# A change to a kernel

A Trainium2 kernel in Tile for eight cores. Each change is traced through the code before it is run; then its result is given, and at the end why.

## The inputs

From the reference program:

~~~python
kernel_name = 'mk_seq_preln_d1_jaxref_r8_30e4da'
_drawn_inputs = setup_float32
def setup_float32(seed: int=0):
    np.random.seed(seed)
    _w = jnp.asarray
    def _L0_attn_setup():
        import math
        import jax, jax.numpy as jnp
        import numpy as np
        N_EMBD = 128
        N_HEAD = 16
        HEAD_DIM = N_EMBD // N_HEAD
        key = jax.random.key(0)
        k1, k2, k3, k4, k5 = jax.random.split(key, 5)
        B, T, C = (1, 512, N_EMBD)
        s = 1.0 / math.sqrt(C)
        return {'x': jax.random.normal(k1, (B, T, C), dtype=jnp.float32), 'w_qkv': jax.random.normal(k2, (C, 3 * C), dtype=jnp.float32) * s, 'b_qkv': jnp.zeros((3 * C,), dtype=jnp.float32), 'w_proj': jax.random.normal(k3, (C, C), dtype=jnp.float32) * s, 'b_proj': jnp.zeros((C,), dtype=jnp.float32)}
    _L0_attn_in = _L0_attn_setup()
    def _L0_ffn_setup():
        import jax, jax.numpy as jnp
        import numpy as np
        B, S, D, H, E = (4, 256, 128, 512, 8)
        THRESHOLD = 0.5
        key = jax.random.key(0)
        ks = jax.random.split(key, 7)
        s_in = 1.0 / np.sqrt(D)
        s_h = 1.0 / np.sqrt(H)
        return {'x': jax.random.normal(ks[0], (B, S, D), dtype=jnp.float32), 'Wg': jax.random.uniform(ks[1], (D, E), jnp.float32, -s_in, s_in), 'bg': jax.random.uniform(ks[2], (E,), jnp.float32, -s_in, s_in), 'W1': jax.random.uniform(ks[3], (E, D, H), jnp.float32, -s_in, s_in), 'b1': jax.random.uniform(ks[4], (E, H), jnp.float32, -s_in, s_in), 'W2': jax.random.uniform(ks[5], (E, H, D), jnp.float32, -s_h, s_h), 'b2': jax.random.uniform(ks[6], (E, D), jnp.float32, -s_h, s_h)}
    _L0_ffn_in = _L0_ffn_setup()
    _d = {'L0_attn_x': _L0_attn_in['x'], 'L0_attn_w_qkv': _L0_attn_in['w_qkv'], 'L0_attn_b_qkv': _L0_attn_in['b_qkv'], 'L0_attn_w_proj': _L0_attn_in['w_proj'], 'L0_attn_b_proj': _L0_attn_in['b_proj'], 'L0_ffn_Wg': _L0_ffn_in['Wg'], 'L0_ffn_bg': _L0_ffn_in['bg'], 'L0_ffn_W1': _L0_ffn_in['W1'], 'L0_ffn_b1': _L0_ffn_in['b1'], 'L0_ffn_W2': _L0_ffn_in['W2'], 'L0_ffn_b2': _L0_ffn_in['b2']}
    _x0 = _d['L0_attn_x']
    _d['L0_attn_x'] = jax.random.normal(jax.random.fold_in(jax.random.key(0), 1), (8, 512, 128), dtype=_x0.dtype)
    del _x0
    return _d
def setup_float32(seed=0):
    import zlib
    import numpy as np
    out = dict(_drawn_inputs(seed))
    spreads = {'L0_attn_b_qkv': (0.0, 0.1), 'L0_attn_b_proj': (0.0, 0.1)}
    factors = {}
    for name, (base, spread) in spreads.items():
        noise = np.random.default_rng([zlib.crc32(name.encode()), seed]).standard_normal(out[name].shape)
        drawn = base * np.exp(spread * noise) if base else spread * noise
        out[name] = jnp.asarray(drawn.astype(out[name].dtype))
    for name, factor in factors.items():
        out[name] = (out[name] * factor).astype(out[name].dtype)
    return out
def setup_inputs():
    return {k: jnp.asarray(v).astype(jnp.bfloat16) for k, v in setup_float32(0).items()}
~~~

## The kernel

This version passes the check below.

~~~python
import concourse.bass as bass
import concourse.tile as tile
from concourse import mybir
FP32 = mybir.dt.float32
BF16 = mybir.dt.bfloat16
ALU = mybir.AluOpType
ACT = mybir.ActivationFunctionType
GROUPS = [list(range(8))]
EPS = 1e-5
SCALE = 8.0 ** -0.5
def input_shard_spec():
    return {"L0_attn_x": (("core_a", "core_b", "hbm"), None, None)}
def kernel(tc, ins, outs):
    nc = tc.nc
    out = outs[0][:, :, :]
    x_in = ins["L0_attn_x"][0, :, :]
    w_qkv = ins["L0_attn_w_qkv"]
    b_qkv = ins["L0_attn_b_qkv"][:]
    w_proj = ins["L0_attn_w_proj"]
    b_proj = ins["L0_attn_b_proj"][:]
    Wg, bg = ins["L0_ffn_Wg"][:, :], ins["L0_ffn_bg"][:]
    W1, b1 = ins["L0_ffn_W1"][:, :, :], ins["L0_ffn_b1"][:, :]
    W2, b2 = ins["L0_ffn_W2"][:, :, :], ins["L0_ffn_b2"][:, :]
    with (
        tc.sbuf_pool(name="const", bufs=1) as cp,
        tc.sbuf_pool(name="work", bufs=2) as wp,
        tc.psum_pool(name="ps", bufs=1) as pp,
    ):
        xs = cp.tile([128, 4, 128], BF16, name="xs")
        xv = x_in.rearrange("(b p) c -> p b c", p=128)
        nc.sync.dma_start(out=xs[:, 0:1], in_=xv[:, 0:1])
        nc.sync.dma_start(out=xs[:, 1:4], in_=xv[:, 1:4])
        wr = cp.tile([128, 384], BF16, name="wr")
        rb = cp.tile([128, 384], BF16, name="rb")
        nc.gpsimd.memset(rb[0:1], 0.0)
        nc.scalar.dma_start(out=wr[1:128], in_=w_qkv[1:128, :])
        nc.scalar.dma_start(out=rb[1:128], in_=w_qkv[0:1, :].to_broadcast([127, 384]))
        nc.scalar.dma_start(out=wr[0:1], in_=b_qkv.unsqueeze(0))
        bpb = cp.tile([128, 128], BF16, name="bpb")
        nc.sync.dma_start(out=bpb[:], in_=b_proj.unsqueeze(0).to_broadcast([128, 128]))
        wproj = cp.tile([128, 128], BF16, name="wproj")
        nc.sync.dma_start(out=wproj[:], in_=w_proj[:, :])
        wgr = cp.tile([128, 8], BF16, name="wgr")
        rbg = cp.tile([128, 8], BF16, name="rbg")
        nc.gpsimd.memset(rbg[0:1], 0.0)
        nc.sync.dma_start(out=wgr[1:128], in_=Wg[1:128, :])
        nc.sync.dma_start(out=rbg[1:128], in_=Wg[0:1, :].to_broadcast([127, 8]))
        nc.sync.dma_start(out=wgr[0:1], in_=bg.unsqueeze(0))
        w1r = cp.tile([128, 8, 512], BF16, name="w1r")
        rb1 = cp.tile([128, 8, 512], BF16, name="rb1")
        nc.gpsimd.memset(rb1[0:1], 0.0)
        W1v = W1.rearrange("e d h -> d e h")
        nc.sync.dma_start(out=w1r[1:128], in_=W1v[1:128])
        nc.sync.dma_start(out=rb1[1:128], in_=W1v[0:1].to_broadcast([127, 8, 512]))
        nc.sync.dma_start(out=w1r[0:1], in_=b1.unsqueeze(0))
        w2 = cp.tile([128, 8, 4, 128], BF16, name="w2")
        nc.sync.dma_start(out=w2[:], in_=W2.rearrange("e (p c) d -> p e c d", c=4))
        b2p = cp.tile([128, 1024], BF16, name="b2p")
        nc.gpsimd.memset(b2p[:], 0.0)
        nc.sync.dma_start(out=b2p[0:1], in_=b2.rearrange("e d -> (e d)").unsqueeze(0))
        ident = cp.tile([128, 128], BF16, name="ident")
        nc.gpsimd.memset(ident[:], 0.0)
        nc.gpsimd.affine_select(out=ident[:], in_=ident[:], compare_op=ALU.not_equal, fill=1.0,
                                base=0, pattern=[[-1, 128]], channel_multiplier=1)
        e0 = cp.tile([128, 128], BF16, name="e0")
        nc.gpsimd.memset(e0[:], 0.0)
        nc.gpsimd.memset(e0[0:1], 1.0)
        mhalf = cp.tile([128, 4], FP32, name="mhalf")
        nc.gpsimd.memset(mhalf[:], -0.5)
        dummy = cp.tile([128, 1], FP32, name="dummy")
        nc.scalar.activation(out=dummy[:], in_=mhalf[:, 0:1], func=ACT.Exp)
        wq = cp.tile([128, 4, 4, 32], BF16, name="wq")
        wk = cp.tile([128, 4, 4, 32], BF16, name="wk")
        wv = cp.tile([128, 16, 9], BF16, name="wv")
        nc.gpsimd.memset(wq[:], 0.0)
        nc.gpsimd.memset(wk[:], 0.0)
        nc.gpsimd.memset(wv[:], 0.0)
        def wview(t, lo):
            return t[:, lo:lo + 128].rearrange("p (g i d) -> p g i d", g=4, i=4)
        nc.vector.tensor_tensor(out=wq[:, :, :, 0:8], in0=wview(wr, 0), in1=wview(rb, 0), op=ALU.subtract)
        nc.vector.tensor_tensor(out=wk[:, :, :, 0:8], in0=wview(wr, 128), in1=wview(rb, 128), op=ALU.subtract)
        vv = lambda t: t[:, 256:384].rearrange("p (h d) -> p h d", d=8)
        nc.vector.tensor_tensor(out=wv[:, :, 0:8], in0=vv(wr), in1=vv(rb), op=ALU.subtract)
        nc.vector.memset(wv[0:1, :, 8:9], 1.0)
        wg = cp.tile([128, 8], BF16, name="wg")
        nc.gpsimd.tensor_tensor(out=wg[:], in0=wgr[:], in1=rbg[:], op=ALU.subtract)
        w1 = cp.tile([128, 8, 4, 128], BF16, name="w1")
        for e in range(8):
            nc.gpsimd.tensor_tensor(out=w1[:, e].rearrange("p c j -> p j c"), in0=w1r[:, e].rearrange("p (j c) -> p j c", c=4),
                                    in1=rb1[:, e].rearrange("p (j c) -> p j c", c=4), op=ALU.subtract)
        xn = cp.tile([128, 4, 128], BF16, name="xn")
        nc.gpsimd.memset(xn[:, :, 0:1], 1.0)
        xb = cp.tile([128, 4, 128], FP32, name="xb")
        xnT = cp.tile([128, 4, 128], BF16, name="xnT")
        qT = cp.tile([128, 4, 4, 128], BF16, name="qT")
        kT = cp.tile([128, 4, 4, 128], BF16, name="kT")
        V = cp.tile([128, 4, 16, 9], BF16, name="V")
        def layernorm(src, dst, tag):
            st = wp.tile([128, 6], FP32, name="st", tag="st" + tag)
            mv = wp.tile([128, 2], FP32, name="mv", tag="mv" + tag)
            rs = wp.tile([128, 1], FP32, name="rs", tag="rs" + tag)
            nc.vector.bn_stats(out=st[:], in_=src)
            nc.vector.bn_aggr(out=mv[:], in_=st[:])
            nc.gpsimd.tensor_scalar(out=rs[:], in0=mv[:, 1:2], scalar1=EPS, scalar2=None, op0=ALU.add)
            nc.gpsimd.tensor_tensor(out=rs[:], in0=rs[:], in1=mhalf[:, 0:1], op=ALU.pow)
            nc.vector.tensor_scalar(out=dst, in0=src[:, 1:128], scalar1=mv[:, 0:1], scalar2=rs[:],
                                    op0=ALU.subtract, op1=ALU.mult)
        for b in range(4):
            layernorm(xs[:, b], xn[:, b, 1:128], "1")
            pt = pp.tile([128, 128], BF16, name="pt", tag="m")
            nc.tensor.transpose(pt[:], xn[:, b], ident[:])
            nc.scalar.copy(out=xnT[:, b], in_=pt[:])
            pq = pp.tile([128, 512], FP32, name="pq", tag="h", bufs=2)
            for g in range(4):
                nc.tensor.matmul(pq[:, g * 128:(g + 1) * 128], wq[:, g].rearrange("p i r -> p (i r)"), xnT[:, b], start=True, stop=True)
            nc.vector.tensor_copy(out=qT[:, b], in_=pq[:].rearrange("p (g t) -> p g t", g=4))
            pk = pp.tile([128, 512], FP32, name="pk", tag="h", bufs=2)
            for g in range(4):
                nc.tensor.matmul(pk[:, g * 128:(g + 1) * 128], wk[:, g].rearrange("p i r -> p (i r)"), xnT[:, b], start=True, stop=True)
            nc.scalar.copy(out=kT[:, b], in_=pk[:].rearrange("p (g t) -> p g t", g=4))
            pv = pp.tile([128, 144], FP32, name="pv", tag="m")
            nc.tensor.matmul(pv[:], xnT[:, b], wv[:].rearrange("p h d -> p (h d)"), start=True, stop=True)
            nc.vector.tensor_copy(out=V[:, b].rearrange("p h d -> p (h d)"), in_=pv[:])
        nc.gpsimd.tensor_tensor(out=xb[:], in0=xs[:], in1=bpb[:].unsqueeze(1).to_broadcast([128, 4, 128]), op=ALU.add)
        mine = cp.tile([128, 4, 128], BF16, name="mine")
        x1s = cp.tile([128, 4, 128], FP32, name="x1s")
        xn2 = cp.tile([128, 4, 128], BF16, name="xn2")
        nc.gpsimd.memset(xn2[:, :, 0:1], 1.0)
        def attention(qb):
            po = pp.tile([128, 16, 9], FP32, name="po", tag="o")
            for n, kb in enumerate(range(qb, -1, -1)):
                P = wp.tile([128, 4, 4, 128], BF16, name="P", tag="P", bufs=3)
                for i in range(4):
                    S = pp.tile([128, 4, 128], FP32, name="S", tag="S", bufs=3)
                    for g in range(4):
                        nc.tensor.matmul(S[:, g], kT[32 * i:32 * i + 32, kb, g], qT[32 * i:32 * i + 32, qb, g],
                                         start=True, stop=True)
                    nc.scalar.activation(out=P[:, i], in_=S[:], func=ACT.Exp, scale=SCALE)
                    if kb == qb:
                        nc.gpsimd.affine_select(out=P[:, i], in_=P[:, i], compare_op=ALU.is_ge, fill=0.0, base=0,
                                                pattern=[[0, 4], [1, 128]], channel_multiplier=-1)
                for i in range(4):
                    for g in range(4):
                        h = 4 * g + i
                        nc.tensor.matmul(po[:, h], P[:, i, g], V[:, kb, h], start=(n == 0 and i == 0 and g == 0),
                                         stop=(n == qb), skip_group_check=True)
            rec = wp.tile([128, 16, 1], FP32, name="rec")
            nc.vector.reciprocal(rec[:], po[:, :, 8:9])
            at = wp.tile([128, 16, 8], BF16, name="at")
            nc.vector.tensor_tensor(out=at[:], in0=po[:, :, 0:8], in1=rec[:].to_broadcast([128, 16, 8]), op=ALU.mult)
            return at
        def ffn(qb, at, act_experts):
            pt = pp.tile([128, 128], BF16, name="pt", tag="m")
            nc.tensor.transpose(pt[:], at[:].rearrange("p h d -> p (h d)"), ident[:])
            aT = wp.tile([128, 128], BF16, name="aT")
            nc.vector.tensor_copy(out=aT[:], in_=pt[:])
            pj = pp.tile([128, 128], FP32, name="pj", tag="m")
            nc.tensor.matmul(pj[:], aT[:], wproj[:], start=True, stop=True)
            nc.vector.tensor_tensor(out=x1s[:, qb], in0=pj[:], in1=xb[:, qb], op=ALU.add)
            layernorm(x1s[:, qb], xn2[:, qb, 1:128], "2")
            pt2 = pp.tile([128, 128], BF16, name="pt2", tag="m")
            nc.tensor.transpose(pt2[:], xn2[:, qb], ident[:])
            xT = wp.tile([128, 128], BF16, name="xT")
            nc.vector.tensor_copy(out=xT[:], in_=pt2[:])
            pg = pp.tile([128, 8], FP32, name="pg", tag="m")
            nc.tensor.matmul(pg[:], xT[:], wg[:], start=True, stop=True)
            th = wp.tile([128, 8], FP32, name="th")
            nc.scalar.activation(out=th[:], in_=pg[:], func=ACT.Tanh, scale=0.5)
            pr = wp.tile([128, 8], FP32, name="pr")
            nc.vector.tensor_scalar(out=pr[:], in0=th[:], scalar1=0.5, scalar2=0.5, op0=ALU.mult, op1=ALU.add)
            wt = wp.tile([128, 8], FP32, name="wt")
            nc.vector.scalar_tensor_tensor(out=wt[:], in0=pr[:], scalar=0.5, in1=pr[:], op0=ALU.is_gt, op1=ALU.mult)
            acc = wp.tile([128, 128], FP32, name="acc")
            for half in range(2):
                y = pp.tile([128, 4, 128], FP32, name="y", tag="y")
                nc.tensor.matmul(y[:].rearrange("p e d -> p (e d)"), e0[:], b2p[:, half * 512:(half + 1) * 512],
                                 start=True, stop=False, skip_group_check=True)
                for j in range(4):
                    e = half * 4 + j
                    hp = pp.tile([128, 4, 128], FP32, name="hp", tag="h", bufs=2)
                    for c in range(4):
                        nc.tensor.matmul(hp[:, c], w1[:, e, c], xT[:], start=True, stop=True)
                    hT = wp.tile([128, 4, 128], BF16, name="hT", bufs=3)
                    if e in act_experts:
                        nc.scalar.activation(out=hT[:], in_=hp[:], func=ACT.Relu)
                    else:
                        nc.vector.tensor_scalar_max(hT[:], hp[:], 0.0)
                    for c in range(4):
                        nc.tensor.matmul(y[:, j], hT[:, c], w2[:, e, c], start=False, stop=(c == 3), skip_group_check=True)
                for j in range(4):
                    e = half * 4 + j
                    last = e == 7
                    nc.vector.scalar_tensor_tensor(out=mine[:, qb] if last else acc[:], in0=y[:, j], scalar=wt[:, e:e + 1],
                                                   in1=x1s[:, qb] if e == 0 else acc[:], op0=ALU.mult, op1=ALU.add)
        ats = {}
        for qb in range(4):
            ats[qb] = attention(qb)
            if qb > 0:
                ffn(qb - 1, ats[qb - 1], (1, 4, 6))
        ffn(3, ats[3], (1, 3, 5, 7))
        every = cp.tile([128, 8, 512], BF16, name="every")
        with tc.collective(replica_groups=GROUPS, shared_outs=[every[:]], sems=1) as cc:
            (recv,) = cc.sems
            inc = cc.remote_dma_broadcast_einops(every[:], mine[:].rearrange("p b c -> p (b c)"), remote_sem=recv,
                                                 repeat="R p f -> S p R f")
            cc.wait_inc(recv, inc, acquire=[every[:]])
        ov = out.rearrange("r (b p) c -> p r b c", p=128)
        for r in range(8):
            nc.sync.dma_start(out=ov[:, r], in_=every[:, r].rearrange("p (b c) -> p b c", b=4))
~~~

## The check

Each version is built for the chip and then run in the instruction-level simulator with its race detector on. The run must end, and the outputs must be finite and agree with the reference within bounds. A version can fail by a data race, a semaphore race, a deadlock, NaN or inf, wrong values, a read of memory that it has not written, or a refusal by the build. The simulator fills memory that was never written with NaN and refuses most reads of bytes that still belong to an earlier tile. Tile gives a tile its slot at its first write; tiles of one tag take their slots in the order in which the code first writes them, while other ready work may be reordered; a deadlock over slots is found when the kernel is built. The race detector takes semaphore waits and drains, with what follows from them, as order. Queue order serves between TensorE's matmuls and transposes, except in the row-tile case below; on another engine it does not order a compute instruction's write after an earlier compute instruction's read, whatever the distance. It also counts as data races, when nothing orders them, two engines on one PSUM bank and 32-partition quadrant, reads included; two matmuls from different row tiles of one tiling mode into one bank and quadrant; and two Pool instructions in which different Q7 cores both read or both write the same 16 partitions, the cores being counted from each operand's start partition. A wait on an engine's compute instruction covers its earlier compute instructions. Most reads of SBUF or PSUM bytes last written under another tensor's name are refused, padding included.

## Change 1, to the kernel above

~~~diff
--- before.py
+++ after.py
@@ -3,8 +3,10 @@
 from concourse import mybir
 FP32 = mybir.dt.float32
 BF16 = mybir.dt.bfloat16
+U32 = mybir.dt.uint32
 ALU = mybir.AluOpType
 ACT = mybir.ActivationFunctionType
+ENG = mybir.EngineType
 GROUPS = [list(range(8))]
 EPS = 1e-5
 SCALE = 8.0 ** -0.5
@@ -25,179 +27,352 @@
         tc.sbuf_pool(name="const", bufs=1) as cp,
         tc.sbuf_pool(name="work", bufs=2) as wp,
         tc.psum_pool(name="ps", bufs=1) as pp,
+        tc.manual_schedule(engines={ENG.PE, ENG.Activation, ENG.DVE, ENG.Pool, ENG.SP}),
     ):
+        V_, G_, A_, P_ = nc.vector, nc.gpsimd, nc.scalar, nc.tensor
         xs = cp.tile([128, 4, 128], BF16, name="xs")
-        xv = x_in.rearrange("(b p) c -> p b c", p=128)
-        nc.sync.dma_start(out=xs[:, 0:1], in_=xv[:, 0:1])
-        nc.sync.dma_start(out=xs[:, 1:4], in_=xv[:, 1:4])
         wr = cp.tile([128, 384], BF16, name="wr")
         rb = cp.tile([128, 384], BF16, name="rb")
-        nc.gpsimd.memset(rb[0:1], 0.0)
-        nc.scalar.dma_start(out=wr[1:128], in_=w_qkv[1:128, :])
-        nc.scalar.dma_start(out=rb[1:128], in_=w_qkv[0:1, :].to_broadcast([127, 384]))
-        nc.scalar.dma_start(out=wr[0:1], in_=b_qkv.unsqueeze(0))
         bpb = cp.tile([128, 128], BF16, name="bpb")
-        nc.sync.dma_start(out=bpb[:], in_=b_proj.unsqueeze(0).to_broadcast([128, 128]))
         wproj = cp.tile([128, 128], BF16, name="wproj")
-        nc.sync.dma_start(out=wproj[:], in_=w_proj[:, :])
-        wgr = cp.tile([128, 8], BF16, name="wgr")
-        rbg = cp.tile([128, 8], BF16, name="rbg")
-        nc.gpsimd.memset(rbg[0:1], 0.0)
-        nc.sync.dma_start(out=wgr[1:128], in_=Wg[1:128, :])
-        nc.sync.dma_start(out=rbg[1:128], in_=Wg[0:1, :].to_broadcast([127, 8]))
-        nc.sync.dma_start(out=wgr[0:1], in_=bg.unsqueeze(0))
+        wg = cp.tile([128, 8], BF16, name="wg")
+        wg0 = cp.tile([128, 8], BF16, name="wg0")
         w1r = cp.tile([128, 8, 512], BF16, name="w1r")
         rb1 = cp.tile([128, 8, 512], BF16, name="rb1")
-        nc.gpsimd.memset(rb1[0:1], 0.0)
-        W1v = W1.rearrange("e d h -> d e h")
-        nc.sync.dma_start(out=w1r[1:128], in_=W1v[1:128])
-        nc.sync.dma_start(out=rb1[1:128], in_=W1v[0:1].to_broadcast([127, 8, 512]))
-        nc.sync.dma_start(out=w1r[0:1], in_=b1.unsqueeze(0))
         w2 = cp.tile([128, 8, 4, 128], BF16, name="w2")
-        nc.sync.dma_start(out=w2[:], in_=W2.rearrange("e (p c) d -> p e c d", c=4))
-        b2p = cp.tile([128, 1024], BF16, name="b2p")
-        nc.gpsimd.memset(b2p[:], 0.0)
-        nc.sync.dma_start(out=b2p[0:1], in_=b2.rearrange("e d -> (e d)").unsqueeze(0))
+        b2s = cp.tile([8, 128], BF16, name="b2s")
+        zt = cp.tile([8, 512], BF16, name="zt")
+        mhalf = cp.tile([128, 4], FP32, name="mhalf")
+        dummy = cp.tile([128, 1], FP32, name="dummy")
         ident = cp.tile([128, 128], BF16, name="ident")
-        nc.gpsimd.memset(ident[:], 0.0)
-        nc.gpsimd.affine_select(out=ident[:], in_=ident[:], compare_op=ALU.not_equal, fill=1.0,
-                                base=0, pattern=[[-1, 128]], channel_multiplier=1)
-        e0 = cp.tile([128, 128], BF16, name="e0")
-        nc.gpsimd.memset(e0[:], 0.0)
-        nc.gpsimd.memset(e0[0:1], 1.0)
-        mhalf = cp.tile([128, 4], FP32, name="mhalf")
-        nc.gpsimd.memset(mhalf[:], -0.5)
-        dummy = cp.tile([128, 1], FP32, name="dummy")
-        nc.scalar.activation(out=dummy[:], in_=mhalf[:, 0:1], func=ACT.Exp)
         wq = cp.tile([128, 4, 4, 32], BF16, name="wq")
         wk = cp.tile([128, 4, 4, 32], BF16, name="wk")
         wv = cp.tile([128, 16, 9], BF16, name="wv")
-        nc.gpsimd.memset(wq[:], 0.0)
-        nc.gpsimd.memset(wk[:], 0.0)
-        nc.gpsimd.memset(wv[:], 0.0)
+        w1 = cp.tile([128, 8, 512], BF16, name="w1")
+        xn = cp.tile([128, 4, 128], BF16, name="xn")
+        xb = cp.tile([128, 4, 128], FP32, name="xb")
+        xnT = [cp.tile([128, 128], BF16, name=f"xnT{b}") for b in range(4)]
+        qT = [cp.tile([128, 4, 128], BF16, name=f"qT{b}") for b in range(4)]
+        kT = [cp.tile([128, 4, 128], BF16, name=f"kT{b}") for b in range(4)]
+        V = [cp.tile([128, 16, 9], BF16, name=f"V{b}") for b in range(4)]
+        PT = {(qb, kb): cp.tile([128, 4, 4, 128], BF16, name=f"P{qb}{kb}") for qb in range(4) for kb in range(qb + 1)}
+        at = [cp.tile([128, 16, 8], BF16, name=f"at{b}") for b in range(4)]
+        x1s = [cp.tile([128, 128], FP32, name=f"x1s{b}") for b in range(4)]
+        xn2 = [cp.tile([128, 128], BF16, name=f"xn2{b}") for b in range(4)]
+        xT = [cp.tile([128, 128], BF16, name=f"xT{b}") for b in range(4)]
+        wt = [cp.tile([128, 8], BF16, name=f"wt{b}") for b in range(4)]
+        wT = [cp.tile([8, 128], BF16, name=f"wT{b}") for b in range(4)]
+        wB = [cp.tile([128, 8, 128], BF16, name=f"wB{b}") for b in range(4)]
+        mine = cp.tile([128, 4, 128], BF16, name="mine")
+        xv = x_in.rearrange("(b p) c -> p b c", p=128)
+        W1v = W1.rearrange("e d h -> d e h")
+        W2v = W2.rearrange("e (p c) d -> p e c d", c=4)
+        sy = nc.sync
+        sy.dma_start(out=xs[:, 0:1], in_=xv[:, 0:1])
+        A_.dma_start(out=wr[1:128], in_=w_qkv[1:128, :])
+        sy.dma_start(out=rb[1:128], in_=w_qkv[0:1, :].to_broadcast([127, 384]))
+        A_.dma_start(out=wr[0:1], in_=b_qkv.unsqueeze(0))
+        sy.dma_start(out=xs[:, 1:4], in_=xv[:, 1:4])
+        sy.dma_start(out=bpb[:], in_=b_proj.unsqueeze(0).to_broadcast([128, 128]))
+        sy.dma_start(out=wproj[:], in_=w_proj[:, :])
+        sy.dma_start(out=w1r[0:1], in_=b1.unsqueeze(0))
+        sy.dma_start(out=w1r[1:128, 0:4], in_=W1v[1:128, 0:4])
+        sy.dma_start(out=rb1[1:128, 0:4], in_=W1v[0:1, 0:4].to_broadcast([127, 4, 512]))
+        sy.dma_start(out=wg[1:128], in_=Wg[1:128, :])
+        sy.dma_start(out=wg[0:1], in_=bg.unsqueeze(0))
+        sy.dma_start(out=wg0[:], in_=Wg[0:1, :].to_broadcast([128, 8]))
+        V_.memset(zt[:].bitcast(U32), 0)
+        sy.dma_start(out=rb1[0:1], in_=zt[:])
+        sy.dma_start(out=w2[:, 0:4], in_=W2v[:, 0:4])
+        sy.dma_start(out=w1r[1:128, 4:8], in_=W1v[1:128, 4:8])
+        sy.dma_start(out=rb1[1:128, 4:8], in_=W1v[0:1, 4:8].to_broadcast([127, 4, 512]))
+        sy.dma_start(out=b2s[:], in_=b2[:, :])
+        sy.dma_start(out=w2[:, 4:8], in_=W2v[:, 4:8])
+        V_.memset(wq[:].bitcast(U32), 0)
+        V_.memset(wk[:].bitcast(U32), 0)
+        V_.memset(wv[:], 0.0)
+        V_.memset(wv[0:1, :, 8:9], 1.0)
+        V_.memset(rb[0:1].bitcast(U32), 0)
+        G_.memset(mhalf[:], -0.5)
+        A_.activation(out=dummy[:], in_=mhalf[:, 0:1], func=ACT.Exp)
+        G_.memset(ident[:], 0.0)
+        G_.affine_select(out=ident[:], in_=ident[:], compare_op=ALU.not_equal, fill=1.0,
+                         base=0, pattern=[[-1, 128]], channel_multiplier=1)
+        G_.memset(xn[:, :, 0:1], 1.0)
+        class Sched:
+            LAT = {"PE": {"PE": 0.0, "ACT": 0.19, "DVE": 0.19, "Pool": 0.2},
+                   "ACT": {"PE": 0.17, "ACT": 0.13, "DVE": 0.16, "Pool": 0.18},
+                   "DVE": {"PE": 0.17, "ACT": 0.17, "DVE": 0.13, "Pool": 0.17},
+                   "Pool": {"PE": 0.17, "ACT": 0.17, "DVE": 0.1, "Pool": 0.1}}
+            def __init__(self):
+                self.ops = {}
+                self.banks = {"S": 1, "h": 2, "y": 1, "m": 1}
+            def add(self, name, eng, dur, deps, fn, take=None, give=None, at=0.0, prio=0.0, mode=0):
+                assert name not in self.ops, name
+                self.ops[name] = dict(name=name, eng=eng, dur=dur, deps=deps, fn=fn, take=take, give=give, at=at, prio=prio, mode=mode)
+            def run(self, free):
+                ops = self.ops
+                rank = {}
+                users = {n: [] for n in ops}
+                for n, o in ops.items():
+                    for d in o["deps"]:
+                        users[d].append(n)
+                def height(n):
+                    if n not in rank:
+                        o = ops[n]
+                        rank[n] = o["dur"] + max([self.LAT[o["eng"]][ops[u]["eng"]] + height(u) for u in users[n]], default=0.0)
+                    return rank[n]
+                for n in ops:
+                    height(n)
+                end, order, left = {}, [], dict(ops)
+                slots = {t: [0.0] * k for t, k in self.banks.items()}
+                held = {}
+                mode = 0
+                while left:
+                    best = None
+                    for n, o in left.items():
+                        if any(d not in end for d in o["deps"]):
+                            continue
+                        if o["take"] and not slots[o["take"][0]]:
+                            continue
+                        t = max([free[o["eng"]], o["at"]] + [end[d] + self.LAT[ops[d]["eng"]][o["eng"]] for d in o["deps"]])
+                        if o["take"]:
+                            t = max(t, min(slots[o["take"][0]]))
+                        if o["eng"] == "PE" and o["mode"] != mode:
+                            t += 0.1
+                        key = (round(t, 3), -(rank[n] + o["prio"]), n)
+                        if best is None or key < best[0]:
+                            best = (key, n, t)
+                    assert best, ("stuck", list(left))
+                    _, n, t = best
+                    o = left.pop(n)
+                    e = t + o["dur"]
+                    end[n] = e
+                    free[o["eng"]] = e
+                    if o["eng"] == "PE":
+                        mode = o["mode"]
+                    if o["take"]:
+                        tag, key = o["take"]
+                        slots[tag].remove(min(slots[tag]))
+                        held[tag, key] = True
+                    if o["give"]:
+                        held.pop(o["give"])
+                        slots[o["give"][0]].append(e + 0.17)
+                    order.append((t, n))
+                self.order, self.end = order, end
+                return [ops[n]["fn"] for _, n in sorted(order, key=lambda z: z[0])]
+        s = Sched()
+        add = s.add
+        T = {}
+        def tile_ps(key, shape, dt, tag, bufs=1):
+            T[key] = pp.tile(shape, dt, name=key[0], tag=tag, bufs=bufs)
+            return T[key]
+        def tile_sb(key, shape, dt, bufs=4):
+            T[key] = wp.tile(shape, dt, name=key[0], tag=key[0], bufs=bufs)
+            return T[key]
+        COL = 0.066
+        COLD = 0.107
+        st = cp.tile([128, 4, 6], FP32, name="st")
+        mv = cp.tile([128, 4, 2], FP32, name="mv")
+        rs1 = cp.tile([128, 4], FP32, name="rs1")
         def wview(t, lo):
             return t[:, lo:lo + 128].rearrange("p (g i d) -> p g i d", g=4, i=4)
-        nc.vector.tensor_tensor(out=wq[:, :, :, 0:8], in0=wview(wr, 0), in1=wview(rb, 0), op=ALU.subtract)
-        nc.vector.tensor_tensor(out=wk[:, :, :, 0:8], in0=wview(wr, 128), in1=wview(rb, 128), op=ALU.subtract)
-        vv = lambda t: t[:, 256:384].rearrange("p (h d) -> p h d", d=8)
-        nc.vector.tensor_tensor(out=wv[:, :, 0:8], in0=vv(wr), in1=vv(rb), op=ALU.subtract)
-        nc.vector.memset(wv[0:1, :, 8:9], 1.0)
-        wg = cp.tile([128, 8], BF16, name="wg")
-        nc.gpsimd.tensor_tensor(out=wg[:], in0=wgr[:], in1=rbg[:], op=ALU.subtract)
-        w1 = cp.tile([128, 8, 4, 128], BF16, name="w1")
+        def vview(t):
+            return t[:, 256:384].rearrange("p (h d) -> p h d", d=8)
+        WARR, X0, X1 = 3.6, 2.2, 4.0
+        add("wq", "DVE", 0.135, [], lambda: V_.tensor_tensor(out=wq[:, :, :, 0:8], in0=wview(wr, 0), in1=wview(rb, 0), op=ALU.subtract), at=WARR, prio=50)
+        add("wk", "DVE", 0.135, [], lambda: V_.tensor_tensor(out=wk[:, :, :, 0:8], in0=wview(wr, 128), in1=wview(rb, 128), op=ALU.subtract), at=WARR, prio=49)
+        add("wv", "DVE", 0.135, [], lambda: V_.tensor_tensor(out=wv[:, :, 0:8], in0=vview(wr), in1=vview(rb), op=ALU.subtract), at=WARR)
+        add("xb", "Pool", 1.1, [], lambda: G_.tensor_tensor(out=xb[:], in0=xs[:], in1=bpb[:].unsqueeze(1).to_broadcast([128, 4, 128]), op=ALU.add), at=8.0)
+        def rstd(rs, var):
+            G_.tensor_scalar(out=rs, in0=var, scalar1=EPS, scalar2=None, op0=ALU.add)
+            G_.tensor_tensor(out=rs, in0=rs, in1=mhalf[:, 0:rs.shape[-1]], op=ALU.pow)
+        def ln1(bs, at):
+            def stats(b):
+                return lambda: V_.bn_stats(out=st[:, b], in_=xs[:, b])
+            def aggr(b):
+                return lambda: V_.bn_aggr(out=mv[:, b], in_=st[:, b])
+            for b in bs:
+                add(f"bn{b}", "DVE", 0.2, [], stats(b), at=at)
+                add(f"ag{b}", "DVE", 0.075, [f"bn{b}"], aggr(b))
+            lo, hi = bs[0], bs[-1] + 1
+            add(f"rs{lo}", "Pool", 0.8, [f"ag{b}" for b in bs],
+                lambda: rstd(rs1[:, lo:hi], mv[:, lo:hi, 1:2].rearrange("p b o -> p (b o)")))
+        ln1([0], X0)
+        ln1([1, 2, 3], X1)
+        def qkv(b):
+            c = 0.107
+            src = f"rs{min(b, 1)}"
+            add(f"nm{b}", "DVE", 0.22, [src], lambda: V_.tensor_scalar(
+                out=xn[:, b, 1:128], in0=xs[:, b, 1:128], scalar1=mv[:, b, 0:1], scalar2=rs1[:, b:b + 1], op0=ALU.subtract, op1=ALU.mult))
+            add(f"t{b}", "PE", c, [f"nm{b}"], lambda: P_.transpose(tile_ps(("pt", b), [128, 128], BF16, "m")[:], xn[:, b], ident[:]), take=("m", f"t{b}"))
+            if b == 0:
+                add(f"xt{b}", "ACT", 0.158, [f"t{b}"], lambda: A_.copy(out=xnT[b][:], in_=T["pt", b][:]), give=("m", f"t{b}"))
+            else:
+                add(f"xt{b}", "DVE", 0.131, [f"t{b}"], lambda: V_.tensor_copy(out=xnT[b][:], in_=T["pt", b][:]), give=("m", f"t{b}"))
+            def mm(w, key):
+                def go():
+                    p = tile_ps((key, b), [128, 4, 128], FP32, "h", 2)
+                    for g in range(4):
+                        P_.matmul(p[:, g], w[:, g].rearrange("p i r -> p (i r)"), xnT[b][:], start=True, stop=True)
+                return go
+            add(f"q{b}", "PE", 4 * c, [f"xt{b}", "wq"], mm(wq, "pq"), take=("h", f"q{b}"))
+            add(f"k{b}", "PE", 4 * c, [f"xt{b}", "wk"], mm(wk, "pk"), take=("h", f"k{b}"))
+            add(f"qe{b}", "DVE", 0.6, [f"q{b}"], lambda: V_.tensor_copy(out=qT[b][:], in_=T["pq", b][:]), give=("h", f"q{b}"))
+            if b in (0, 3):
+                add(f"ke{b}", "ACT", 0.48, [f"k{b}"], lambda: A_.copy(out=kT[b][:], in_=T["pk", b][:]), give=("h", f"k{b}"))
+            else:
+                add(f"ke{b}", "DVE", 0.6, [f"k{b}"], lambda: V_.tensor_copy(out=kT[b][:], in_=T["pk", b][:]), give=("h", f"k{b}"))
+            add(f"v{b}", "PE", 0.12, [f"xt{b}", "wv"], lambda: P_.matmul(
+                tile_ps(("pv", b), [128, 144], FP32, "y")[:], xnT[b][:], wv[:].rearrange("p h d -> p (h d)"), start=True, stop=True), take=("y", f"v{b}"))
+            add(f"ve{b}", "DVE", 0.215, [f"v{b}"], lambda: V_.tensor_copy(
+                out=V[b][:].rearrange("p h d -> p (h d)"), in_=T["pv", b][:]), give=("y", f"v{b}"))
+        for b in range(4):
+            qkv(b)
+        def attn(qb, kb):
+            u = f"{qb}{kb}"
+            P = PT[qb, kb]
+            def mm():
+                S = tile_ps(("S", qb, kb), [128, 4, 4, 128], FP32, "S")
+                for g in range(4):
+                    for i in range(4):
+                        P_.matmul(S[:, i, g], kT[kb][32 * i:32 * i + 32, g], qT[qb][32 * i:32 * i + 32, g], start=True, stop=True)
+            def ex(i):
+                return lambda: A_.activation(out=P[:, i:i + 2], in_=T["S", qb, kb][:, i:i + 2], func=ACT.Exp, scale=SCALE)
+            def mask(i):
+                return lambda: G_.affine_select(out=P[:, i:i + 2], in_=P[:, i:i + 2], compare_op=ALU.is_ge, fill=0.0, base=0,
+                                                pattern=[[0, 8], [1, 128]], channel_multiplier=-1)
+            prev = f"{qb}{kb + 1}" if kb < qb else (f"{qb - 1}0" if qb else None)
+            add("s" + u, "PE", 0.35, [f"qe{qb}", f"ke{kb}"] + (["eb" + prev] if prev else []), mm, take=("S", u), mode=1)
+            add("ea" + u, "ACT", 0.904, ["s" + u], ex(0))
+            add("eb" + u, "ACT", 0.904, ["s" + u, "ea" + u], ex(2), give=("S", u))
+            if kb == qb:
+                add("ma" + u, "Pool", 1.033, ["ea" + u], mask(0))
+                add("mb" + u, "Pool", 1.033, ["eb" + u], mask(2))
+        def pvs(qb):
+            kbs = list(range(qb, -1, -1))
+            parts = [kbs] if qb == 0 else [kbs[:-1], kbs[-1:]]
+            def go(part, first, last):
+                def f():
+                    po = tile_ps(("po", qb), [128, 16, 9], FP32, "m") if first else T["po", qb]
+                    for n, kb in enumerate(part):
+                        for i in range(4):
+                            for g in range(4):
+                                h = 4 * g + i
+                                P_.matmul(po[:, h], PT[qb, kb][:, i, g], V[kb][:, h], start=(first and n == 0 and i == 0 and g == 0),
+                                          stop=(last and kb == 0), skip_group_check=True)
+                return f
+            for k, part in enumerate(parts):
+                deps = [f"ve{kb}" for kb in part] + [f"eb{qb}{kb}" for kb in part]
+                if qb in part:
+                    deps += [f"ma{qb}{qb}", f"mb{qb}{qb}"]
+                if k == 0 and qb:
+                    deps.append(f"wbe{qb - 1}1")
+                if k == 1:
+                    deps.append(f"pv{qb}0")
+                add(f"pv{qb}{k}", "PE", 0.43 * len(part), deps, go(part, k == 0, k == len(parts) - 1),
+                    take=("m", f"o{qb}") if k == 0 else None)
+            add(f"rec{qb}", "DVE", 0.165, [f"pv{qb}{len(parts) - 1}"], lambda: V_.reciprocal(
+                tile_sb(("rec", qb), [128, 16, 1], FP32)[:], T["po", qb][:, :, 8:9]))
+            add(f"at{qb}", "DVE", 0.2, [f"rec{qb}"], lambda: V_.tensor_tensor(
+                out=at[qb][:], in0=T["po", qb][:, :, 0:8], in1=T["rec", qb][:].to_broadcast([128, 16, 8]), op=ALU.mult), give=("m", f"o{qb}"))
+        def prologue(qb):
+            add(f"ta{qb}", "PE", COL, [f"at{qb}"], lambda: P_.transpose(
+                tile_ps(("pa", qb), [128, 128], BF16, "m")[:], at[qb][:].rearrange("p h d -> p (h d)"), ident[:]), take=("m", f"ta{qb}"))
+            add(f"ate{qb}", "DVE", 0.131, [f"ta{qb}"], lambda: V_.tensor_copy(
+                out=tile_sb(("aT", qb), [128, 128], BF16)[:], in_=T["pa", qb][:]), give=("m", f"ta{qb}"))
+            add(f"pj{qb}", "PE", COL, [f"ate{qb}"], lambda: P_.matmul(
+                tile_ps(("pj", qb), [128, 128], FP32, "m")[:], T["aT", qb][:], wproj[:], start=True, stop=True), take=("m", f"pj{qb}"))
+            add(f"x1{qb}", "DVE", 0.2, [f"pj{qb}", "xb"], lambda: V_.tensor_tensor(
+                out=x1s[qb][:], in0=T["pj", qb][:], in1=xb[:, qb], op=ALU.add), give=("m", f"pj{qb}"))
+            add(f"bs{qb}", "DVE", 0.2, [f"x1{qb}"], lambda: V_.bn_stats(out=tile_sb(("st2", qb), [128, 6], FP32)[:], in_=x1s[qb][:]))
+            add(f"ba{qb}", "DVE", 0.075, [f"bs{qb}"], lambda: V_.bn_aggr(out=tile_sb(("mv2", qb), [128, 2], FP32)[:], in_=T["st2", qb][:]))
+            add(f"rs2{qb}", "Pool", 0.78, [f"ba{qb}"], lambda: rstd(tile_sb(("rs2", qb), [128, 1], FP32)[:], T["mv2", qb][:, 1:2]), prio=20)
+            add(f"c0{qb}", "Pool", 0.34, [f"rs2{qb}"], lambda: G_.tensor_scalar(
+                out=tile_sb(("c0", qb), [128, 1], FP32)[:], in0=x1s[qb][:, 0:1], scalar1=T["mv2", qb][:, 0:1], scalar2=T["rs2", qb][:],
+                op0=ALU.subtract, op1=ALU.mult))
+            add(f"n2{qb}", "DVE", 0.256, [f"rs2{qb}"], lambda: V_.tensor_scalar(
+                out=xn2[qb][:, 1:128], in0=x1s[qb][:, 1:128], scalar1=T["mv2", qb][:, 0:1], scalar2=T["rs2", qb][:], op0=ALU.subtract, op1=ALU.mult))
+            add(f"tb{qb}", "PE", COL, [f"n2{qb}"], lambda: P_.transpose(
+                tile_ps(("px", qb), [128, 128], BF16, "m")[:], xn2[qb][:], ident[:]), take=("m", f"tb{qb}"))
+            add(f"xT{qb}", "DVE", 0.131, [f"tb{qb}"], lambda: V_.tensor_copy(out=xT[qb][:], in_=T["px", qb][:]), give=("m", f"tb{qb}"))
+            add(f"pg{qb}", "PE", 0.02, [f"xT{qb}"], lambda: P_.matmul(
+                tile_ps(("pg", qb), [128, 8], FP32, "m")[:], xT[qb][:], wg[:], start=True, stop=True), take=("m", f"pg{qb}"))
+            add(f"z{qb}", "DVE", 0.138, [f"pg{qb}", f"c0{qb}"], lambda: V_.scalar_tensor_tensor(
+                out=tile_sb(("z", qb), [128, 8], FP32)[:], in0=wg0[:], scalar=T["c0", qb][:], in1=T["pg", qb][:], op0=ALU.mult, op1=ALU.add),
+                give=("m", f"pg{qb}"))
+            add(f"th{qb}", "ACT", 0.1, [f"z{qb}"], lambda: A_.activation(
+                out=tile_sb(("th", qb), [128, 8], FP32)[:], in_=T["z", qb][:], func=ACT.Tanh, scale=0.5), prio=20)
+            add(f"pr{qb}", "DVE", 0.07, [f"th{qb}"], lambda: V_.tensor_scalar(
+                out=tile_sb(("pr", qb), [128, 8], FP32)[:], in0=T["th", qb][:], scalar1=0.5, scalar2=0.5, op0=ALU.mult, op1=ALU.add))
+            add(f"wt{qb}", "DVE", 0.08, [f"pr{qb}"], lambda: V_.scalar_tensor_tensor(
+                out=wt[qb][:], in0=T["pr", qb][:], scalar=0.5, in1=T["pr", qb][:], op0=ALU.is_gt, op1=ALU.mult))
+            for half in range(2):
+                def bc(half=half):
+                    p = tile_ps(("pw", qb, half), [128, 4, 128], FP32, "m")
+                    for j in range(4):
+                        e = 4 * half + j
+                        P_.matmul(p[:, j], wt[qb][:, e:e + 1].to_broadcast([128, 128]), ident[:], start=True, stop=True)
+                add(f"wb{qb}{half}", "PE", 4 * COL, [f"wt{qb}"], bc, take=("m", f"wb{qb}{half}"))
+                eng = "ACT" if half == 0 else "DVE"
+                def ev(half=half, eng=eng):
+                    o = wB[qb][:, 4 * half:4 * half + 4]
+                    if eng == "ACT":
+                        A_.copy(out=o, in_=T["pw", qb, half][:])
+                    else:
+                        V_.tensor_copy(out=o, in_=T["pw", qb, half][:])
+                add(f"wbe{qb}{half}", eng, 0.48 if eng == "ACT" else 0.6, [f"wb{qb}{half}"], ev, give=("m", f"wb{qb}{half}"), prio=10)
+            add(f"tw{qb}", "PE", COL, [f"wt{qb}"], lambda: P_.transpose(
+                tile_ps(("pwt", qb), [8, 128], BF16, "m")[:], wt[qb][:], ident[:]), take=("m", f"tw{qb}"))
+            add(f"wT{qb}", "DVE", 0.131, [f"tw{qb}"], lambda: V_.tensor_copy(out=wT[qb][:], in_=T["pwt", qb][:]), give=("m", f"tw{qb}"))
+        def prep_w1(e, eng, at):
+            E = {"DVE": V_, "Pool": G_}[eng]
+            add(f"w1{e}", eng, 0.335 if eng == "DVE" else 1.1, [], lambda: E.tensor_tensor(
+                out=w1[:, e], in0=w1r[:, e], in1=rb1[:, e], op=ALU.subtract), at=at, prio=-100 if eng == "Pool" else -3)
         for e in range(8):
-            nc.gpsimd.tensor_tensor(out=w1[:, e].rearrange("p c j -> p j c"), in0=w1r[:, e].rearrange("p (j c) -> p j c", c=4),
-                                    in1=rb1[:, e].rearrange("p (j c) -> p j c", c=4), op=ALU.subtract)
-        xn = cp.tile([128, 4, 128], BF16, name="xn")
-        nc.gpsimd.memset(xn[:, :, 0:1], 1.0)
-        xb = cp.tile([128, 4, 128], FP32, name="xb")
-        xnT = cp.tile([128, 4, 128], BF16, name="xnT")
-        qT = cp.tile([128, 4, 4, 128], BF16, name="qT")
-        kT = cp.tile([128, 4, 4, 128], BF16, name="kT")
-        V = cp.tile([128, 4, 16, 9], BF16, name="V")
-        def layernorm(src, dst, tag):
-            st = wp.tile([128, 6], FP32, name="st", tag="st" + tag)
-            mv = wp.tile([128, 2], FP32, name="mv", tag="mv" + tag)
-            rs = wp.tile([128, 1], FP32, name="rs", tag="rs" + tag)
-            nc.vector.bn_stats(out=st[:], in_=src)
-            nc.vector.bn_aggr(out=mv[:], in_=st[:])
-            nc.gpsimd.tensor_scalar(out=rs[:], in0=mv[:, 1:2], scalar1=EPS, scalar2=None, op0=ALU.add)
-            nc.gpsimd.tensor_tensor(out=rs[:], in0=rs[:], in1=mhalf[:, 0:1], op=ALU.pow)
-            nc.vector.tensor_scalar(out=dst, in0=src[:, 1:128], scalar1=mv[:, 0:1], scalar2=rs[:],
-                                    op0=ALU.subtract, op1=ALU.mult)
+            prep_w1(e, "Pool" if e % 2 else "DVE", 9.0 if e < 4 else 13.5)
+        def ffn(qb):
+            on_act = ON_ACT[qb]
+            add(f"yi{qb}", "PE", COL, [f"wT{qb}"], lambda: P_.matmul(
+                tile_ps(("y", qb), [128, 128], FP32, "y")[:], wT[qb][:], b2s[:], start=True, stop=False, skip_group_check=True), take=("y", f"y{qb}"))
+            for e in range(8):
+                u = f"{qb}{e}"
+                half = e // 4
+                act = e in on_act
+                if act:
+                    add("xw" + u, "Pool", 0.38, [f"xT{qb}", f"wbe{qb}{half}"], lambda e=e: G_.tensor_tensor(
+                        out=tile_sb(("xw", qb, e), [128, 128], BF16)[:], in0=xT[qb][:], in1=wB[qb][:, e], op=ALU.mult))
+                def h(e=e, act=act):
+                    hp = tile_ps(("hp", qb, e), [128, 4, 128], FP32, "h", 2)
+                    src = T["xw", qb, e] if act else xT[qb]
+                    for c in range(4):
+                        P_.matmul(hp[:, c], w1[:, e].rearrange("p (j c) -> p c j", c=4)[:, c], src[:], start=True, stop=True)
+                add("h" + u, "PE", 4 * COL, ["xw" + u if act else f"xT{qb}", f"w1{e}"], h, take=("h", u))
+                def r(e=e, act=act):
+                    hT = tile_sb(("hT", qb, e), [128, 4, 128], BF16, bufs=6)
+                    if act:
+                        A_.activation(out=hT[:], in_=T["hp", qb, e][:], func=ACT.Relu)
+                    else:
+                        V_.scalar_tensor_tensor(out=hT[:], in0=T["hp", qb, e][:], scalar=0.0,
+                                                in1=wB[qb][:, e:e + 1].to_broadcast([128, 4, 128]), op0=ALU.max, op1=ALU.mult)
+                add("r" + u, "ACT" if act else "DVE", 0.48 if act else 0.6, ["h" + u] + ([] if act else [f"wbe{qb}{half}"]), r, give=("h", u))
+                def y(e=e):
+                    for c in range(4):
+                        P_.matmul(T["y", qb][:], T["hT", qb, e][:, c], w2[:, e, c], start=False, stop=(e == 7 and c == 3), skip_group_check=True)
+                add("y" + u, "PE", 4 * COL, ["r" + u] + ([f"y{qb}{e - 1}"] if e else [f"yi{qb}"]), y)
+            add(f"out{qb}", "DVE", 0.2, [f"y{qb}7"], lambda: V_.tensor_tensor(
+                out=mine[:, qb], in0=T["y", qb][:], in1=x1s[qb][:], op=ALU.add), give=("y", f"y{qb}"))
+        ON_ACT = [(3, 6), (0, 3, 6), (0, 2, 4, 6), (0, 2, 4, 6)]
+        for qb in range(4):
+            for kb in range(qb, -1, -1):
+                attn(qb, kb)
+            pvs(qb)
+            prologue(qb)
+            ffn(qb)
         for b in range(4):
-            layernorm(xs[:, b], xn[:, b, 1:128], "1")
-            pt = pp.tile([128, 128], BF16, name="pt", tag="m")
-            nc.tensor.transpose(pt[:], xn[:, b], ident[:])
-            nc.scalar.copy(out=xnT[:, b], in_=pt[:])
-            pq = pp.tile([128, 512], FP32, name="pq", tag="h", bufs=2)
-            for g in range(4):
-                nc.tensor.matmul(pq[:, g * 128:(g + 1) * 128], wq[:, g].rearrange("p i r -> p (i r)"), xnT[:, b], start=True, stop=True)
-            nc.vector.tensor_copy(out=qT[:, b], in_=pq[:].rearrange("p (g t) -> p g t", g=4))
-            pk = pp.tile([128, 512], FP32, name="pk", tag="h", bufs=2)
-            for g in range(4):
-                nc.tensor.matmul(pk[:, g * 128:(g + 1) * 128], wk[:, g].rearrange("p i r -> p (i r)"), xnT[:, b], start=True, stop=True)
-            nc.scalar.copy(out=kT[:, b], in_=pk[:].rearrange("p (g t) -> p g t", g=4))
-            pv = pp.tile([128, 144], FP32, name="pv", tag="m")
-            nc.tensor.matmul(pv[:], xnT[:, b], wv[:].rearrange("p h d -> p (h d)"), start=True, stop=True)
-            nc.vector.tensor_copy(out=V[:, b].rearrange("p h d -> p (h d)"), in_=pv[:])
-        nc.gpsimd.tensor_tensor(out=xb[:], in0=xs[:], in1=bpb[:].unsqueeze(1).to_broadcast([128, 4, 128]), op=ALU.add)
-        mine = cp.tile([128, 4, 128], BF16, name="mine")
-        x1s = cp.tile([128, 4, 128], FP32, name="x1s")
-        xn2 = cp.tile([128, 4, 128], BF16, name="xn2")
-        nc.gpsimd.memset(xn2[:, :, 0:1], 1.0)
-        def attention(qb):
-            po = pp.tile([128, 16, 9], FP32, name="po", tag="o")
-            for n, kb in enumerate(range(qb, -1, -1)):
-                P = wp.tile([128, 4, 4, 128], BF16, name="P", tag="P", bufs=3)
-                for i in range(4):
-                    S = pp.tile([128, 4, 128], FP32, name="S", tag="S", bufs=3)
-                    for g in range(4):
-                        nc.tensor.matmul(S[:, g], kT[32 * i:32 * i + 32, kb, g], qT[32 * i:32 * i + 32, qb, g],
-                                         start=True, stop=True)
-                    nc.scalar.activation(out=P[:, i], in_=S[:], func=ACT.Exp, scale=SCALE)
-                    if kb == qb:
-                        nc.gpsimd.affine_select(out=P[:, i], in_=P[:, i], compare_op=ALU.is_ge, fill=0.0, base=0,
-                                                pattern=[[0, 4], [1, 128]], channel_multiplier=-1)
-                for i in range(4):
-                    for g in range(4):
-                        h = 4 * g + i
-                        nc.tensor.matmul(po[:, h], P[:, i, g], V[:, kb, h], start=(n == 0 and i == 0 and g == 0),
-                                         stop=(n == qb), skip_group_check=True)
-            rec = wp.tile([128, 16, 1], FP32, name="rec")
-            nc.vector.reciprocal(rec[:], po[:, :, 8:9])
-            at = wp.tile([128, 16, 8], BF16, name="at")
-            nc.vector.tensor_tensor(out=at[:], in0=po[:, :, 0:8], in1=rec[:].to_broadcast([128, 16, 8]), op=ALU.mult)
-            return at
-        def ffn(qb, at, act_experts):
-            pt = pp.tile([128, 128], BF16, name="pt", tag="m")
-            nc.tensor.transpose(pt[:], at[:].rearrange("p h d -> p (h d)"), ident[:])
-            aT = wp.tile([128, 128], BF16, name="aT")
-            nc.vector.tensor_copy(out=aT[:], in_=pt[:])
-            pj = pp.tile([128, 128], FP32, name="pj", tag="m")
-            nc.tensor.matmul(pj[:], aT[:], wproj[:], start=True, stop=True)
-            nc.vector.tensor_tensor(out=x1s[:, qb], in0=pj[:], in1=xb[:, qb], op=ALU.add)
-            layernorm(x1s[:, qb], xn2[:, qb, 1:128], "2")
-            pt2 = pp.tile([128, 128], BF16, name="pt2", tag="m")
-            nc.tensor.transpose(pt2[:], xn2[:, qb], ident[:])
-            xT = wp.tile([128, 128], BF16, name="xT")
-            nc.vector.tensor_copy(out=xT[:], in_=pt2[:])
-            pg = pp.tile([128, 8], FP32, name="pg", tag="m")
-            nc.tensor.matmul(pg[:], xT[:], wg[:], start=True, stop=True)
-            th = wp.tile([128, 8], FP32, name="th")
-            nc.scalar.activation(out=th[:], in_=pg[:], func=ACT.Tanh, scale=0.5)
-            pr = wp.tile([128, 8], FP32, name="pr")
-            nc.vector.tensor_scalar(out=pr[:], in0=th[:], scalar1=0.5, scalar2=0.5, op0=ALU.mult, op1=ALU.add)
-            wt = wp.tile([128, 8], FP32, name="wt")
-            nc.vector.scalar_tensor_tensor(out=wt[:], in0=pr[:], scalar=0.5, in1=pr[:], op0=ALU.is_gt, op1=ALU.mult)
-            acc = wp.tile([128, 128], FP32, name="acc")
-            for half in range(2):
-                y = pp.tile([128, 4, 128], FP32, name="y", tag="y")
-                nc.tensor.matmul(y[:].rearrange("p e d -> p (e d)"), e0[:], b2p[:, half * 512:(half + 1) * 512],
-                                 start=True, stop=False, skip_group_check=True)
-                for j in range(4):
-                    e = half * 4 + j
-                    hp = pp.tile([128, 4, 128], FP32, name="hp", tag="h", bufs=2)
-                    for c in range(4):
-                        nc.tensor.matmul(hp[:, c], w1[:, e, c], xT[:], start=True, stop=True)
-                    hT = wp.tile([128, 4, 128], BF16, name="hT", bufs=3)
-                    if e in act_experts:
-                        nc.scalar.activation(out=hT[:], in_=hp[:], func=ACT.Relu)
-                    else:
-                        nc.vector.tensor_scalar_max(hT[:], hp[:], 0.0)
-                    for c in range(4):
-                        nc.tensor.matmul(y[:, j], hT[:, c], w2[:, e, c], start=False, stop=(c == 3), skip_group_check=True)
-                for j in range(4):
-                    e = half * 4 + j
-                    last = e == 7
-                    nc.vector.scalar_tensor_tensor(out=mine[:, qb] if last else acc[:], in0=y[:, j], scalar=wt[:, e:e + 1],
-                                                   in1=x1s[:, qb] if e == 0 else acc[:], op0=ALU.mult, op1=ALU.add)
-        ats = {}
-        for qb in range(4):
-            ats[qb] = attention(qb)
-            if qb > 0:
-                ffn(qb - 1, ats[qb - 1], (1, 4, 6))
-        ffn(3, ats[3], (1, 3, 5, 7))
+            G_.memset(xn2[b][:, 0:1], 1.0)
+        for fn in s.run({"PE": 0.0, "ACT": 3.6, "DVE": 2.0, "Pool": 2.6}):
+            fn()
         every = cp.tile([128, 8, 512], BF16, name="every")
         with tc.collective(replica_groups=GROUPS, shared_outs=[every[:]], sems=1) as cc:
             (recv,) = cc.sems
~~~

### Trace

1. Hunks in order.
   - Imports gain `U32` and `ENG`. A `tc.manual_schedule` over five engines wraps the body.
   - Tiles are declared up front, with per-block tiles (`xnT`, `qT`, `kT`, `V`) in place of slices.
   - The DMAs are regrouped. `rb1[0:1]` is zeroed by a DMA from `zt`; `wg`/`wg0` replace `wgr`/`rbg`; `b2s` replaces `b2p`/`e0`.
   - `Sched` orders closures. PSUM tags become S (1 buffer, 4 banks), h (2), y (1) and m (1).
   - Attention uses one S tile per (qb, kb). The FFN scales hidden values by `wB`, or its input by `xw`, and `y` sums all experts.
   - The collective and the output DMAs are unchanged.

2. PSUM space. `S` is `[128, 4, 4, 128]` FP32, which is 8192 B or four banks; h takes two, y one, m one. The sum is eight of eight banks. `po` and `pv` are 144*4 = 576 B; `pw` and `hp` are 2048 B. The SBUF use is led by `PT`, 10*4 KiB, with `wB` at 8 KiB and the four big weight tiles at 32 KiB, far below the usable size.

3. Row tiles in S. `P_.matmul(S[:, i, g], kT[kb][32 * i:...` sends row tile i to `S[:, i]`, which is 4*128*4 = 2048 B, exactly bank i. For g=0 the banks are 0,1,2,3, and g=3 repeats this. No two row tiles share a bank. `ex(0)` reads banks 0 and 1 after g=3, i=1; the two remaining matmuls write banks 2 and 3. The Trainium skill allows one instruction to read several PSUM banks. The next S takes the slot only after `eb`.

4. Emission order. `run` sorts by start time. Could a consumer precede its producer? Its start is at least `end[d] + LAT`, and every duration is positive, so it is strictly later. A taker starts no earlier than the giver's end plus 0.17, so for S, h, y and m the releasing op is emitted before the next taker. Per-engine order also follows `free`.

5. Stuck test in `Sched`. m is held by `o{qb}` from `pv{qb}0` to `at{qb}`. For qb=1, `pv10` needs `ve1`, `eb11`, the masks and `wbe01` before it takes m; `pv11` then needs `eb10` and `ve0`, neither of which takes m, since `qe1` was already met. For qb=3 the rest is `eb30` and `ve0`. y held by `y0` needs `wbe` (m) and h. An h held by a DVE expert waits for `wbe`, which needs m only. No cycle among the modelled banks appears.

6. Unmodelled slots: `hT` bufs=6, `xw` bufs=4. `y{qb}{e}` chains on e-1, so could six later `hT` starve expert 0? For qb=0 expert 0 is on DVE, and its longer y chain gives it the higher rank. For qb=1, DVE owns 1,2,4,5,7, only five; a sixth needs ACT to run r3 or r6 before r0, against rank. For qb=2,3 DVE owns four. `xw` has at most four per block, consumed by `h`. An older block's backlog could add to this, but each next block waits on a whole attention step. The exact order is not computable by hand; the risk is small.

7. Closures. `qkv`, `attn`, `prologue` and `prep_w1` take parameters; loop variables inside are bound by `half=half`, `e=e`, `act=act`, `go(part, ...)`. `ON_ACT` is set before `ffn` is called. Every `T[...]` read follows the op that made it through `deps`: `T["c0", qb]` in `z` has `c0{qb}`.

8. Initial writes. `rb[0:1]` is memset on DVE and rows 1..127 by DMA; `wr` and `w1r` get both parts; `rb1[0:1]` comes from `zt`. `xn` and each `xn2[b]` get column 0 before `s.run`. `wq`/`wk` are zeroed before the subtractions. `mhalf` has four columns and `rstd` uses one or three. `wg` rows 0 and 1..127 are both loaded. `b2s`, `wT` are whole `[8, 128]`. No first read lacks a writer.

9. Algebra. Row 0 of `wg` is bg against `xn2` column 0 = 1, and `z = wg0*c0 + pg` restores feature 0. `wb`: lhsT is column e broadcast and rhs is `ident`, giving `wt[n, e]` on every partition. `wt` is never negative, so Relu of the `xw` product equals w*relu, with the bias row scaled also. `yi` gives the sum of w*b2. The `(j c)` index matches W2's `(p c)`. Gating compares FP32 `pr`; only the weight is rounded to BF16. Values hold.

10. Accumulation. `yi` has start over 128 partitions and clears the bank's bits, then 32 matmuls add into its 128 columns. Its K=8 is another tiling mode than K=128, so the row-tile clause for one mode does not bite. `po` starts once at n=0,i=0,g=0; the other heads use disjoint columns whose bits are clear, as the Trainium skill describes. The two `pvs` parts keep start false after the first.

11. Operands. `z` and the DVE `r` each have a single PSUM tensor. Pool ops touch SBUF only. The transposes write even BF16 runs into PSUM. `affine_select` now sees `[128, 2, 4, 128]` with pattern `[[0, 8], [1, 128]]`: both have 1024 elements and the same order, so the mask is t ≥ k. Is the grouping refused? No printed line says.

12. `sy.dma_start(out=rb1[0:1], in_=zt[:])` is `[1, 8, 512]` from `[8, 512]`: 4096 elements each, eight rows of 1 KiB. The destination stays in partition 0 and the source steps dim 0. Whether the builder demands equal rank is not shown; the data path is legal.

13. Synchronisation. No hand semaphores are added; Tile still tracks the tiles' accesses. `mine` is written by `out{qb}` for all four blocks before the collective is traced, and `cc.wait_inc(... acquire=[every[:]])` remains.

14. Weighing: no certain fault emerged. The leftover risks are a builder refusal over ranks (steps 11, 12) and a slot deadlock on `hT` or `xw` (step 6). The riskiest new access is the row-tiled write into one four-bank S tile, closed by `S[:, i, g]` giving each row tile its own bank. The forecast is a pass.

Verdict before the run: it passes the check (chance of passing: 75 in 100).

### Result

The version deadlocked.

~~~text
concourse.bass_interp.DeadlockException: Deadlock detected!
Tile xw_943 (needed by I-944, InstTensorTensor from kernel.py::343) is waiting for a slot of tag 'xw' (without tag= or offset=, a tile's tag is its name) of pool 'work' (bufs=4); all of that tag's slots are held by xw_503, xw_708, xw_896, xw_898.
If the tiles on a line above must be live at the same time, raise bufs= for their tag or give some of them another tag.
Core 0, ins I-947, InstTensorScalarPtr from kernel.py::291 deadlocked waiting for instruction I-944, InstTensorTensor from kernel.py::343 to start in instruction I-947
Core 0, ins I-955, InstTensorTensor from kernel.py::343 deadlocked waiting for instruction I-944, InstTensorTensor from kernel.py::343 to start in instruction I-955
Core 0, ins I-955, InstTensorTensor from kernel.py::343 deadlocked waiting for instruction I-947, InstTensorScalarPtr from kernel.py::291 to start in instruction I-955
Core 0, ins I-964, InstMatmult from kernel.py::349 deadlocked waiting for instruction I-944, InstTensorTensor from kernel.py::343 to complete in instruction I-964
Core 0, ins I-965, InstMatmult from kernel.py::349 deadlocked waiting for instruction I-944, InstTensorTensor from kernel.py::343 to complete in instruction I-965
Core 0, ins I-965, InstMatmult from kernel.py::349 deadlocked waiting for instruction I-964, InstMatmult from kernel.py::349 to start in instruction I-965
Core 0, ins I-966, InstMatmult from kernel.py::349 deadlocked waiting for instruction I-965, InstMatmult from kernel.py::349 to start in instruction I-966
Core 0, ins I-967, InstMatmult from kernel.py::349 deadlocked waiting for instruction I-944, In
~~~

## Trying a fix

The message says that I-944, an `xw` multiply, waits to place `xw_943` while xw_503, xw_708, xw_896 and xw_898 hold all four slots. Matmuls I-964 and I-965 from line 349 wait behind it; the tail is cut. `Sched.banks` models only S, h, y and m, so Pool may emit an `xw` as soon as `xT` and `wbe` are ready, however many older `h` readers are still unemitted. Likely the held tiles' readers stand behind I-964 on PE, closing the cycle. Step 6 noticed this slot but trusted four per block. `tile_sb` with its default `bufs=4`, shared by 2+3+4+4=13 tiles over the blocks, sets it off. A repair needs a slot for every live tile: thirteen, whatever the order. `hT` has the same unmodelled limit, 6 slots for 32 tiles, and gets 32. Modelling both tags would instead alter the whole order.

~~~diff
--- before.py
+++ after.py
@@ -342,5 +342,5 @@
                 if act:
                     add("xw" + u, "Pool", 0.38, [f"xT{qb}", f"wbe{qb}{half}"], lambda e=e: G_.tensor_tensor(
-                        out=tile_sb(("xw", qb, e), [128, 128], BF16)[:], in0=xT[qb][:], in1=wB[qb][:, e], op=ALU.mult))
+                        out=tile_sb(("xw", qb, e), [128, 128], BF16, bufs=13)[:], in0=xT[qb][:], in1=wB[qb][:, e], op=ALU.mult))
                 def h(e=e, act=act):
                     hp = tile_ps(("hp", qb, e), [128, 4, 128], FP32, "h", 2)
@@ -350,5 +350,5 @@
                 add("h" + u, "PE", 4 * COL, ["xw" + u if act else f"xT{qb}", f"w1{e}"], h, take=("h", u))
                 def r(e=e, act=act):
-                    hT = tile_sb(("hT", qb, e), [128, 4, 128], BF16, bufs=6)
+                    hT = tile_sb(("hT", qb, e), [128, 4, 128], BF16, bufs=32)
                     if act:
                         A_.activation(out=hT[:], in_=T["hp", qb, e][:], func=ACT.Relu)
~~~

With 13 and 32 slots no `xw` or `hT` tile ever waits for another's release; the other `tile_sb` tags have one tile per block in four slots, and the PSUM tags are modelled by `Sched`. The buffers take 3.25 and 32 KiB per partition on top of roughly 115 KiB of constants, below about 208 KiB. What remains is a fault that the deadlock hid, such as a race or wrong values, which the trace did not find. Chance of passing: 88 in 100.

The patched version passed the check.

The run confirms that 13 `xw` and 32 `hT` slots remove the deadlock; the patched version was not run on a chip. The patch cures the fault, keeps the order and gives up only SBUF space. No run tested either hunk alone, and the message names only `xw`, so whether the `hT` slots were needed is not shown. That the held tiles' readers stood behind I-964 was a guess, marked likely. "A repair needs a slot for every live tile: thirteen" overstates: thirteen suffices, while modelled slots could serve with fewer.

## Why change 1 failed

The deciding rule comes from the stated check: a tile takes its slot at its first write. As the message shows, that write waits while the tag's slots are held, so a fixed order must not put the freeing readers behind work that waits for that write. Before the change there was no `xw`, and the code wrote each `hT` tile and then at once its `y` matmuls, so a slot's readers always preceded its next writer.

On a chip. The build stops while the instructions are being ordered, so no program exists and nothing reaches a chip.

The trace in hindsight. Step 6 went wrong. It saw the right tags, then set them aside: "`xw` has at most four per block, consumed by `h`" and "each next block waits on a whole attention step". The count per block does not bound live tiles across blocks. Beyond the earlier blocks' attention and `V`, a next block's `pv{qb}0` depends on the previous block only through `wbe{qb-1}1`; no dependency asks for its `h` or `y` to be done.

The operations are also unequal: `xw` needs `xT` and `wbe`, while its reader also needs `w1{e}` and an `h` bank. Thus Pool can run more than four tiles ahead. Step 6's `hT` count had the same per-block limit. Its rank argument also compared experts of one block only: `height` counts the `y` chain still to come, so an early expert's `h` in a later block can outrank a late expert's `h` in an earlier block and go first when both are ready.

Step 4's order of producer before consumer holds for every op, but its release order and step 5 cover the modelled PSUM banks only; `xw` and `hT` have no `take` or `give`. "Not computable by hand" was no ground for "small", since the durations, latencies and dependencies that fix the ranks are printed. Steps 11 and 12 raised builder doubts about lines the patched version keeps, so those were harmless.

To carry over. When a hand-written order is imposed on engines, list every rotating tag that the scheduler does not model as a resource, and count its live tiles across iterations rather than within one. If no dependency forces an old tile's reader to precede the write that reuses its slot, check the emitted order itself: a deadlock is possible until that order is shown to put the reader first or the tag has a slot for every tile.
